# Separate landing buffer for batch 1's split K, and earlier half-swap of batch 1's Q and K, in the raw-Bass macaron kernel

A Trainium2 kernel in raw Bass, reviewed for correctness before it was run.

## The reference

~~~python
import numpy as np
import jax
import jax.numpy as jnp
def _softmax(x, axis=-1):
    return jax.nn.softmax(x, axis=axis)
def _gelu(x):
    return jax.nn.gelu(x, approximate=True)
def _silu(x):
    return jax.nn.silu(x)
def _sigmoid(x):
    return jax.nn.sigmoid(x)
def _layernorm(x, axis=-1, eps=1e-05):
    m = jnp.mean(x, axis=axis, keepdims=True)
    v = jnp.var(x, axis=axis, keepdims=True)
    return (x - m) / jnp.sqrt(v + eps)
def _scatter_add(tgt, idx, src, axis=0):
    return tgt.at[idx].add(src)
def _segment_sum(src, seg, n):
    return jax.ops.segment_sum(src, seg, n)
kernel_name = 'mk_macaron_d1_jaxref_r8_6ba0c9'
def setup_inputs(seed: int=0):
    np.random.seed(seed)
    _w = jnp.asarray
    def _L0_attn_setup():
        import jax, jax.numpy as jnp
        import numpy as np
        N_HEADS = 16
        ROPE_BASE = 10000.0
        def _rope(x):
            B, L, H, Dh = x.shape
            half = Dh // 2
            inv_freq = 1.0 / ROPE_BASE ** (jnp.arange(0, half, dtype=jnp.float32) / half)
            ang = jnp.arange(L, dtype=jnp.float32)[:, None] * inv_freq[None, :]
            cos = jnp.concatenate([jnp.cos(ang), jnp.cos(ang)], axis=-1).astype(x.dtype)
            sin = jnp.concatenate([jnp.sin(ang), jnp.sin(ang)], axis=-1).astype(x.dtype)
            cos = cos[None, :, None, :]
            sin = sin[None, :, None, :]
            x1, x2 = (x[..., :half], x[..., half:])
            rot = jnp.concatenate([-x2, x1], axis=-1)
            return x * cos + rot * sin
        key = jax.random.key(seed)
        k1, k2, k3 = jax.random.split(key, 3)
        B, L, D = (2, 256, 128)
        x = jax.random.normal(k1, (B, L, D), dtype=jnp.float32)
        w_qkv = jax.random.normal(k2, (3 * D, D), dtype=jnp.float32) * D ** (-0.5)
        w_out = jax.random.normal(k3, (D, D), dtype=jnp.float32) * D ** (-0.5)
        return {'x': x, 'w_qkv': w_qkv, 'w_out': w_out}
    _L0_attn_in = _L0_attn_setup()
    def _L0_ffn_setup():
        import jax, jax.numpy as jnp
        import numpy as np
        B, S, DIM = (4, 512, 128)
        BASE_COUPLING = 0.1
        NUM_CYCLES = 3
        def _gelu(x):
            return jax.nn.gelu(x, approximate=False)
        def _coupling_net(h, w1, b1, w2, b2, w3, b3, w4, b4):
            h = _gelu(h @ w1 + b1)
            h = _gelu(h @ w2 + b2)
            h = _gelu(h @ w3 + b3)
            return jax.nn.sigmoid(h @ w4 + b4)
        def _global_net(h, w1, b1, w2, b2, w3, b3):
            h = _gelu(h @ w1 + b1)
            h = _gelu(h @ w2 + b2)
            return jax.nn.sigmoid(h @ w3 + b3)
        def _twist(x):
            o_r, o_i, p_r, p_i = jnp.split(x, 4, axis=-1)
            return jnp.concatenate([p_r, -p_i, -o_r, o_i], axis=-1)
        key = jax.random.key(seed)
        ks = jax.random.split(key, 9)
        d = DIM
        def w(k, fan_in, fan_out):
            return jax.random.normal(k, (fan_in, fan_out), dtype=jnp.float32) / np.sqrt(fan_in).astype(np.float32)
        inp = {'x': jax.random.normal(ks[0], (B, S, d), dtype=jnp.float32)}
        cn_dims = [(d, d), (d, d // 2), (d // 2, d // 4), (d // 4, 1)]
        for i, (a, b) in enumerate(cn_dims):
            inp[f'cn_w{i + 1}'] = w(ks[1 + i], a, b)
            inp[f'cn_b{i + 1}'] = jnp.zeros((b,), dtype=jnp.float32)
        gc_dims = [(d, d // 2), (d // 2, d // 4), (d // 4, 1)]
        for i, (a, b) in enumerate(gc_dims):
            inp[f'gc_w{i + 1}'] = w(ks[5 + i], a, b)
            inp[f'gc_b{i + 1}'] = jnp.zeros((b,), dtype=jnp.float32)
        inp['adaptive_range'] = jnp.full((1,), 0.2, dtype=jnp.float32)
        return inp
    _L0_ffn_in = _L0_ffn_setup()
    _d = {'L0_attn_x': _L0_attn_in['x'], 'L0_attn_w_qkv': _L0_attn_in['w_qkv'], 'L0_attn_w_out': _L0_attn_in['w_out'], 'L0_ffn_cn_w1': _L0_ffn_in['cn_w1'], 'L0_ffn_cn_b1': _L0_ffn_in['cn_b1'], 'L0_ffn_cn_w2': _L0_ffn_in['cn_w2'], 'L0_ffn_cn_b2': _L0_ffn_in['cn_b2'], 'L0_ffn_cn_w3': _L0_ffn_in['cn_w3'], 'L0_ffn_cn_b3': _L0_ffn_in['cn_b3'], 'L0_ffn_cn_w4': _L0_ffn_in['cn_w4'], 'L0_ffn_cn_b4': _L0_ffn_in['cn_b4'], 'L0_ffn_gc_w1': _L0_ffn_in['gc_w1'], 'L0_ffn_gc_b1': _L0_ffn_in['gc_b1'], 'L0_ffn_gc_w2': _L0_ffn_in['gc_w2'], 'L0_ffn_gc_b2': _L0_ffn_in['gc_b2'], 'L0_ffn_gc_w3': _L0_ffn_in['gc_w3'], 'L0_ffn_gc_b3': _L0_ffn_in['gc_b3'], 'L0_ffn_adaptive_range': _L0_ffn_in['adaptive_range']}
    _x0 = _d['L0_attn_x']
    _d['L0_attn_x'] = jax.random.normal(jax.random.fold_in(jax.random.key(seed), 1), (8, 512, 128), dtype=_x0.dtype)
    del _x0
    return _d
def reference(L0_attn_x, L0_attn_w_qkv, L0_attn_w_out, L0_ffn_cn_w1, L0_ffn_cn_b1, L0_ffn_cn_w2, L0_ffn_cn_b2, L0_ffn_cn_w3, L0_ffn_cn_b3, L0_ffn_cn_w4, L0_ffn_cn_b4, L0_ffn_gc_w1, L0_ffn_gc_b1, L0_ffn_gc_w2, L0_ffn_gc_b2, L0_ffn_gc_w3, L0_ffn_gc_b3, L0_ffn_adaptive_range):
    def _L0_attn_ref(x, w_qkv, w_out):
        import jax, jax.numpy as jnp
        import numpy as np
        N_HEADS = 16
        ROPE_BASE = 10000.0
        def _rope(x):
            B, L, H, Dh = x.shape
            half = Dh // 2
            inv_freq = 1.0 / ROPE_BASE ** (jnp.arange(0, half, dtype=jnp.float32) / half)
            ang = jnp.arange(L, dtype=jnp.float32)[:, None] * inv_freq[None, :]
            cos = jnp.concatenate([jnp.cos(ang), jnp.cos(ang)], axis=-1).astype(x.dtype)
            sin = jnp.concatenate([jnp.sin(ang), jnp.sin(ang)], axis=-1).astype(x.dtype)
            cos = cos[None, :, None, :]
            sin = sin[None, :, None, :]
            x1, x2 = (x[..., :half], x[..., half:])
            rot = jnp.concatenate([-x2, x1], axis=-1)
            return x * cos + rot * sin
        B, L, D = x.shape
        H = N_HEADS
        Dh = D // H
        qkv = jnp.einsum('bld,ed->ble', x, w_qkv)
        q, k, v = jnp.split(qkv, 3, axis=-1)
        q = q.reshape(B, L, H, Dh)
        k = k.reshape(B, L, H, Dh)
        v = v.reshape(B, L, H, Dh)
        q = _rope(q)
        k = _rope(k)
        scale = 1.0 / jnp.sqrt(jnp.asarray(Dh, dtype=x.dtype))
        scores = jnp.einsum('blhd,bmhd->bhlm', q, k) * scale
        attn = jax.nn.softmax(scores, axis=-1)
        out = jnp.einsum('bhlm,bmhd->blhd', attn, v).reshape(B, L, D)
        return jnp.einsum('bld,ed->ble', out, w_out)
    def _L0_ffn_ref(x, cn_w1, cn_b1, cn_w2, cn_b2, cn_w3, cn_b3, cn_w4, cn_b4, gc_w1, gc_b1, gc_w2, gc_b2, gc_w3, gc_b3, adaptive_range):
        import jax, jax.numpy as jnp
        import numpy as np
        B, S, DIM = (4, 512, 128)
        BASE_COUPLING = 0.1
        NUM_CYCLES = 3
        def _gelu(x):
            return jax.nn.gelu(x, approximate=False)
        def _coupling_net(h, w1, b1, w2, b2, w3, b3, w4, b4):
            h = _gelu(h @ w1 + b1)
            h = _gelu(h @ w2 + b2)
            h = _gelu(h @ w3 + b3)
            return jax.nn.sigmoid(h @ w4 + b4)
        def _global_net(h, w1, b1, w2, b2, w3, b3):
            h = _gelu(h @ w1 + b1)
            h = _gelu(h @ w2 + b2)
            return jax.nn.sigmoid(h @ w3 + b3)
        def _twist(x):
            o_r, o_i, p_r, p_i = jnp.split(x, 4, axis=-1)
            return jnp.concatenate([p_r, -p_i, -o_r, o_i], axis=-1)
        global_context = x.mean(axis=1, keepdims=True)
        gf = _global_net(global_context, gc_w1, gc_b1, gc_w2, gc_b2, gc_w3, gc_b3)
        out = x
        for _ in range(NUM_CYCLES):
            tf = _coupling_net(out, cn_w1, cn_b1, cn_w2, cn_b2, cn_w3, cn_b3, cn_w4, cn_b4)
            combined = 0.7 * gf + 0.3 * tf
            coupling = BASE_COUPLING + adaptive_range * (combined - 0.5) * 2.0
            out = out + coupling * _twist(out)
        return out
    x = L0_attn_x
    x = x + 0.5 * _L0_ffn_ref(_layernorm(x, axis=-1), L0_ffn_cn_w1, L0_ffn_cn_b1, L0_ffn_cn_w2, L0_ffn_cn_b2, L0_ffn_cn_w3, L0_ffn_cn_b3, L0_ffn_cn_w4, L0_ffn_cn_b4, L0_ffn_gc_w1, L0_ffn_gc_b1, L0_ffn_gc_w2, L0_ffn_gc_b2, L0_ffn_gc_w3, L0_ffn_gc_b3, L0_ffn_adaptive_range)
    x = x + _L0_attn_ref(_layernorm(x, axis=-1), L0_attn_w_qkv, L0_attn_w_out)
    x = x + 0.5 * _L0_ffn_ref(_layernorm(x, axis=-1), L0_ffn_cn_w1, L0_ffn_cn_b1, L0_ffn_cn_w2, L0_ffn_cn_b2, L0_ffn_cn_w3, L0_ffn_cn_b3, L0_ffn_cn_w4, L0_ffn_cn_b4, L0_ffn_gc_w1, L0_ffn_gc_b1, L0_ffn_gc_w2, L0_ffn_gc_b2, L0_ffn_gc_w3, L0_ffn_gc_b3, L0_ffn_adaptive_range)
    return x
_drawn_inputs = setup_inputs
def setup_inputs(seed=0):
    import zlib
    import numpy as np
    out = dict(_drawn_inputs(seed))
    spreads = {'L0_ffn_cn_b1': (0.0, 0.8),
     'L0_ffn_cn_b2': (0.0, 2.0),
     'L0_ffn_cn_b3': (0.0, 2.0),
     'L0_ffn_gc_b1': (0.0, 2.0),
     'L0_ffn_gc_b2': (0.0, 2.0)}
    factors = {'L0_ffn_cn_w1': 7.024,
     'L0_ffn_cn_w2': 6.621,
     'L0_ffn_cn_w3': 5.711,
     'L0_ffn_cn_w4': 3.652,
     'L0_ffn_gc_w1': 64.0,
     'L0_ffn_gc_w2': 64.0,
     'L0_ffn_gc_w3': 8.0}
    for name, (base, spread) in spreads.items():
        noise = np.random.default_rng([zlib.crc32(name.encode()), seed]).standard_normal(out[name].shape)
        drawn = base * np.exp(spread * noise) if base else spread * noise
        out[name] = jnp.asarray(drawn.astype(out[name].dtype))
    for name, factor in factors.items():
        out[name] = (out[name] * factor).astype(out[name].dtype)
    return out
~~~

## The kernel before

This version passed the check below.

Parts that the change does not touch are left out, as marked.

~~~python
from contextlib import ExitStack
import concourse.bass as bass
from concourse import mybir
P = 128
F32 = mybir.dt.float32
BF16 = mybir.dt.bfloat16
ALU = mybir.AluOpType
ACT = mybir.ActivationFunctionType
AX_X = mybir.AxisListType.X
EPS = 1e-5
BASE_COUPLING = 0.1
GF_SHARE, TF_SHARE = 0.7, 0.3
CYCLES = 3
Q_PARTS = [0, 0, 0, 1, 1, 2]
K_PARTS = [0, 1, 2, 0, 1, 0]
TERMS = len(Q_PARTS)
def macaron_kernel(nc, x, w_qkv, w_out, cn, gc, adaptive_range, cos_t, sin_t, ident_t, out):
    B, S, D = x.shape
    H, DH = 16, D // 16
    T = S // P
    HP = H // 2
    HALF = H // 2
    PAIRS = HALF // 2
    G = B // 4
    HEAD_ROWS = TERMS * DH
    MAX_ROW = 2 * HEAD_ROWS
    ROWS = MAX_ROW + 6
    SCALE = float(DH) ** -0.5
    VC = 32
    (w1, b1, w2, b2, w3, b3, w4, b4), (g1, gb1, g2, gb2, g3, gb3) = cn, gc
    with ExitStack() as ctx:
        def sb(name, shape, dt=F32):
            return ctx.enter_context(nc.sbuf_tensor(name, shape, dt))
        def sem(name):
            return ctx.enter_context(nc.semaphore(name))
        ps = ctx.enter_context(nc.psum_tensor("ps", [P, 8, 512], F32))
# ... lines 37 to 54 left out
        cs = sb("cs", [P, G, 3, 4 * T])
        big = sb("big", [P, 8, T * S])
        by_group = big[:].rearrange("p (g j) (b s) -> p g j b s", g=G, b=4)
        xT, h1 = by_group[:, :, 0], by_group[:, :, 1]
        tmp = big[:].rearrange("p (g j) (b t d) -> p g j b t d", g=G, b=4, t=T)[:, :, 2]
        h2, h3 = by_group[:, :, 3, 0:2], by_group[:, :, 3, 2]
        wnat = big[:, 7, 3 * S:3 * S + 4 * D].rearrange("p (a d) -> p a d", a=4)
        probs = big
        xn = st[:, 0:2]
        ra, rb = st[:, 2].rearrange("p t d -> p (t d)"), st[:, 3].rearrange("p t d -> p (t d)")
        oT = st[:, 4:8].rearrange("p g t d -> p g (t d)")
        oT0 = sb("oT0", [P, S])
        first_parts = big[:, 1, :].bitcast(BF16).rearrange("p (k a s) -> p k a s", k=2, a=4)
        on, onT = sb("on", [P, T, D]), sb("onT", [P, S])
        xnT = sb("xnT", [P, 2, S])
        qkf, qksw = sb("qkf", [P, 2, S]), sb("qksw", [P, 2, S])
        rc, rd = sb("rc", [P, S]), sb("rd", [P, S])
        parts = sb("parts", [P, 2, 3, S], BF16)
        qst = sb("qst", [ROWS, 2, HP, S], BF16)
        kst = sb("kst", [ROWS, 2, HP, 2, S], BF16)
        orow = sb("orow", [3, S], BF16)
        vst = sb("vst", [P, 2, T, H, VC])
        nmax = sb("nmax", [P, 2, T, 2, PAIRS])
        nres = sb("nres", [P, T, 2, PAIRS])
        nparts = sb("nparts", [P, T, 2, 3, PAIRS], BF16)
        mrow = sb("mrow", [6 * PAIRS, S], BF16)
        rden = sb("rden", [P, T, H])
        S_ = {}
        for name in (
            "ident_in half_ready ln_var x_first x_in0 x_in1 x_in2 x_in3 w_in w1_in cst_in wc_in st_out setup_dve setup_pool vst_zero vst_one ones_dma ident_ready halves "
            "wT_ready wT_copied ln_stats ln_mv ln_rstd ln_out x_new first_q "
            "xn_ready xT_ready xnT_done q_ready q_done k_ready k_done v_ready v_done swapped rope_a rope_b "
            "rope_c part1 res1 part2 parts_ready fill_even0 fill_even1 fill0 fill1 st_ready st_used s_ready s_used "
            "exp_done pv_ready pv_used pv_step n1 nr1 n2 n3 maxT_ready maxT_done mrow_out0 mrow_out1 "
            "oT_ready oT_rden oT_used on_done onT_ready onT_done proj_ready proj_done kept0 kept1"
        ).split():
            S_[name] = sem(name)
        for g in range(G):
            for name in "T_ready T_copied L1_ready h1_done L2_ready h2_done L3_ready h3_done L4_ready th_done cs0 cs1 cs_ready mul_done upd_dve mul_pool upd_pool gh1_ready gh1_done gh2_ready gh2_done gth_ready gth_done s0_ready half_added".split():
                S_[name, g] = sem(f"{name}_{g}")
        def s(name, g=None):
            return S_[name] if g is None else S_[name, g]
        x_dram = x.rearrange("b (t p) d -> p b t d", p=P)
        out_dram = out.rearrange("b (t p) d -> p b t d", p=P)
        col = lambda v: v.rearrange("(p a) -> p a", a=1)
        def waits_for(eng, semaphore, count):
            if not isinstance(count, int) or count > 0:
                eng.wait_ge(semaphore, count)
        block = ctx.enter_context(nc.Block())
        WC_DMAS = 17
        SWAP_ROWS = PAIRS * DH // 2
        SWAPPED = [(r + SWAP_ROWS) % (2 * SWAP_ROWS) for r in range(2 * SWAP_ROWS)]
        LEAD = H - 4
        LN_CALLS = B // 2
        FILL = 16 * 2 * 2 * TERMS
# ... lines 110 to 112 left out
            with eng.Fori(1, B // 2 - 1) as j:
                for q in range(2):
                    iteration(2 * j + q, q, 2, B - 3)
            iteration(B - 2, (B - 2) % 2, B - 2, B - 2)
        def ahead(i, q, u):
            b, q, h = (i, q, u + LEAD) if u < H - LEAD else (i + 1, 1 - q, u - (H - LEAD))
            n = b * H + h
            if even_first(b):
                h = h // HALF * HALF + 2 * h % HALF + h % HALF // PAIRS
            return b, q, n, h
        def even_first(b):
            return isinstance(b, int) and b == 0
        def filled(batches):
            return FILL * batches - FILL // 2
        def maxima_on(first, last, u):
            return (first >= 0 and last <= B - 1) if u < H - LEAD else (first >= -1 and last <= B - 2)
        def output_T(g, q):
            return oT0[:] if g == 0 and q else oT[:, g]
        def last_heads(i, u):
            return isinstance(i, int) and i == B - 1 and u > H - LEAD
        OUTPUT_AT = {6: 0, 8: 1, 10: 2, 11: 3}
        def score_bank(i, u, mt):
            return mt if last_heads(i, u) else mt % 2
        def global_out(g, step):
            return ps[:, (g + step) % 2, 0:4]
        def coupling(g, k, a):
            v = cs[:, g, a:a + 2, k]
            return v.rearrange("p u t -> p t u").unsqueeze(3).to_broadcast([P, k.stop - k.start, 2, 32])
        @block.sync
        def _(sp):
            def load_x(pair):
                sp.dma_start(xs[:, 2 * pair:2 * pair + 2], x_dram[:, 2 * pair:2 * pair + 2])\
                    .then_inc(s(f"x_in{pair}"), 16)
            sp.dma_start(xs[:, 0], x_dram[:, 0]).then_inc(s("x_first"), 16)
            sp.dma_start(xs[:, 1], x_dram[:, 1]).then_inc(s("x_in0"), 16)
            sp.dma_start(ident[:], ident_t).then_inc(s("ident_in"), 16)
            sp.dma_start(w1s[:], w1).then_inc(s("w1_in"), 16)
            sp.dma_start(b1s[:], col(b1)).then_inc(s("w1_in"), 16)
            load_x(1)
            sp.wait_ge(s("setup_dve"), 1)
            jobs = [(w2s[:], w2), (g1s[:], g1), (g2s[:], g2), (g3s[:], g3),
                    (gb1s[:], col(gb1)), (gb2s[:], col(gb2)),
# ... lines 155 to 159 left out
            assert len(jobs) == WC_DMAS
            for dst, src in jobs:
                sp.dma_start(dst, src).then_inc(s("wc_in"), 16)
            load_x(2)
            load_x(3)
            sp.dma_start(wnat[:, 3], w_out).then_inc(s("w_in"), 16)
            for j in range(2):
                src = w_qkv[j * D:(j + 1) * D].rearrange("(f hp par d) c -> par f d hp c", f=2, par=2, d=DH)
                for par in range(2):
                    for f in range(2):
                        r = 64 * par + 32 * f
                        sp.dma_start(wnat[r:r + 32, j], src[par, f]).then_inc(s("w_in"), 16)
            sp.dma_start(wnat[:, 2], w_qkv[2 * D:3 * D]).then_inc(s("w_in"), 16)
            sp.dma_start(cosb[:], cos_t).then_inc(s("cst_in"), 16)
            sp.dma_start(sinb[:], sin_t).then_inc(s("cst_in"), 16)
            sp.wait_ge(s("setup_pool"), 1)
            for q in range(2):
                for par in range(2):
                    r = MAX_ROW + 3 * par
                    sp.dma_start(kst[r:r + 3, q, :, par, :], orow[:].unsqueeze(1).to_broadcast([3, HP, S]))\
                        .then_inc(s("ones_dma"), 16)
            def stack_part(q, half, k, part, source=parts, pars=(0, 1), count=None):
                pairs = slice(PAIRS * half, PAIRS * (half + 1))
                for par in pars:
                    for t in range(TERMS):
                        if (Q_PARTS, K_PARTS)[k][t] == part:
                            r = HEAD_ROWS * par + t * DH
                            p0 = 64 * par + PAIRS * DH * half
                            dst = kst[r:r + DH, q, pairs, par, :] if k else qst[r:r + DH, q, pairs, :]
                            sp.dma_start(dst, source[p0:p0 + PAIRS * DH, k, part, :])\
                                .then_inc(count or s(f"fill{half}"), 16)
            def fill(b, q, half):
                if half == 0:
                    sp.wait_ge(s("parts_ready"), 2 * b + 1)
                if not isinstance(b, int) or b >= 2:
                    stack_free(b, half)
                for k in range(2):
                    for part in range(3):
                        stack_part(q, half, k, part)
            def stack_free(b, half):
                sp.wait_ge(s("st_ready"), T * (H * (b - 2) + HALF * (half + 1)))
            def iteration(i, q, first, last):
                if first >= 0 and last <= B - 2:
                    fill(i + 1, 1 - q, 1)
                if first >= 0 and last <= B - 3:
                    fill(i + 2, q, 0)
            for part, (q_done, k_done) in enumerate(((3, "part1"), (5, "part2"), (7, "parts_ready"))):
                sp.wait_ge(s("first_q"), q_done)
                stack_part(0, 0, 0, part, first_parts, (0,), s("fill_even0"))
                sp.wait_ge(s(k_done), 1)
                stack_part(0, 0, 1, part, parts, (0,), s("fill_even0"))
            for half, par in ((0, 1), (1, 0), (1, 1)):
                for k in (1, 0):
                    for part in range(3):
                        stack_part(0, half, k, part, parts if k else first_parts, (par,),
                                   s(f"fill{half}") if par else s(f"fill_even{half}"))
            fill(1, 1, 0)
            pipeline(sp, iteration)
            for b in range(B):
                sp.wait_ge(s("x_new"), B + b + 1)
                sp.dma_start(out_dram[:, b], xs[:, b]).then_inc(s("st_out"), 16)
            sp.wait_ge(s("st_out"), 16 * B)
        @block.gpsimd
        def _(pool):
            nc.gpsimd.memset(minus_half[:], -0.5).then_inc(s("half_ready"), 1)
            def multiply(it, g):
                pool.wait_ge(s("cs_ready", g), it + 1)
                b, k = 4 * g + 3, slice(3 * T, 4 * T)
                for a in range(2):
                    last = nc.gpsimd.tensor_tensor(
                        tmp[:, g, 3, :, 64 * a:64 * a + 64].rearrange("p t (u d) -> p t u d", u=2),
                        st[:, b, :, 64 - 64 * a:128 - 64 * a].rearrange("p t (u d) -> p t u d", u=2),
                        coupling(g, k, a), ALU.mult)
                last.then_inc(s("mul_pool", g), 1)
            def update(it, g):
                multiply(it, g)
                pool.wait_ge(s("mul_pool", g), it + 1)
                nc.gpsimd.tensor_tensor(st[:, 4 * g + 3], st[:, 4 * g + 3], tmp[:, g, 3], ALU.add)\
                    .then_inc(s("upd_pool", g), 1)
            def invert(call, slots):
                pool.wait_ge(s("ln_var"), call + 1)
                nc.gpsimd.tensor_tensor(rstd[:, slots], var[:, slots], minus_half[:, slots], ALU.pow)\
                    .then_inc(s("ln_rstd"), 1)
            def cycles(n):
                with pool.Fori(0, CYCLES - 1) as c:
                    for g in range(G):
                        update(CYCLES * n + c, g)
            def rope_and_split(b, k):
                n = 2 * b + k - 1
                pool.wait_ge(s("q_done" if k == 0 else "k_done"), b + 1)
                nc.gpsimd.tensor_tensor(ra[:], qkf[:, k], cosb[:], ALU.mult).then_inc(s("rope_a"), 1)
                pool.wait_ge(s("swapped"), 1 if isinstance(b, int) and b == 0 else n + 2)
                nc.gpsimd.tensor_tensor(rb[:], qksw[:, k], sinb[:], ALU.mult).then_inc(s("rope_b"), 1)
                pool.wait_ge(s("rope_a"), n + 1)
                pool.wait_ge(s("rope_b"), n + 1)
                if not (isinstance(b, int) and 2 * b + k <= 2):
                    for half in range(2):
                        pool.wait_ge(s(f"fill{half}"), filled(b))
                nc.gpsimd.tensor_tensor(parts[:, k, 0], ra[:], rb[:], ALU.add).then_inc(s("part1"), 1)
                nc.gpsimd.tensor_tensor(rc[:], ra[:], rb[:], ALU.add).then_inc(s("rope_c"), 1)
                pool.wait_ge(s("rope_c"), n + 1)
                pool.wait_ge(s("part1"), n + 1)
                nc.gpsimd.tensor_tensor(parts[:, k, 1], rc[:], parts[:, k, 0], ALU.subtract).then_inc(s("part2"), 1)
                nc.gpsimd.tensor_tensor(rd[:], rc[:], parts[:, k, 0], ALU.subtract).then_inc(s("res1"), 1)
                pool.wait_ge(s("res1"), n + 1)
                pool.wait_ge(s("part2"), n + 1)
                nc.gpsimd.tensor_tensor(parts[:, k, 2], rd[:], parts[:, k, 1], ALU.subtract)\
                    .then_inc(s("parts_ready"), 1)
            def iteration(i, q, first, last):
                if first >= 0 and last <= B - 3:
                    invert(LN_CALLS + i + 2, slice(q, q + 1))
                    rope_and_split(i + 2, 0)
                    rope_and_split(i + 2, 1)
            nc.gpsimd.memset(vst[:].rearrange("p q t h c -> p (q t h c)"), 0.0).then_inc(s("vst_zero"), 1)
            pool.wait_ge(s("half_ready"), 1)
            kst_words = kst[:].rearrange("p q h e c -> p q (h e c)").bitcast(F32)
            for pair in range(LN_CALLS):
                invert(pair, slice(2 * pair, 2 * pair + 2))
                if pair == 1:
                    nc.gpsimd.memset(kst_words[:, 0], 0.0)
            pool.wait_ge(s("vst_zero"), 1)
            nc.gpsimd.memset(vst[:].rearrange("p q t h c -> p (q t h) c")[:, :, DH:DH + 1], 1.0)\
                .then_inc(s("vst_one"), 1)
            nc.gpsimd.memset(orow[:], 1.0)
            nc.gpsimd.memset(kst_words[:, 1], 0.0).then_inc(s("setup_pool"), 1)
            cycles(0)
            multiply(CYCLES - 1, 0)
# ... lines 287 to 301 left out
        def _(dve):
            nc.vector.memset(w3s[:], 0.0)
            nc.vector.memset(w4s[:], 0.0).then_inc(s("setup_dve"), 1)
            def token_stats(call, batches, slots):
                for src, k in zip(batches, range(slots.start, slots.stop)):
                    for t in range(T):
                        last = nc.vector.bn_stats(stats[:, k, t], src[:, t])
                if call is not None:
                    last.then_inc(s("ln_stats"), 1)
            def token_variance(call, slots):
# ... lines 312 to 315 left out
                dve.wait_ge(s("ln_mv"), call + 1)
                nc.vector.tensor_scalar(var[:, slots], mv[:, slots, :, 1], EPS, None, ALU.add)\
                    .then_inc(s("ln_var"), 1)
            def normalise_tokens(src, dst, slot, ready):
                for t in range(T):
                    last = nc.vector.tensor_scalar(dst[:, t], src[:, t], mv[:, slot, t, 0:1], rstd[:, slot, t:t + 1],
                                                   ALU.subtract, ALU.mult)
                last.then_inc(ready, 1)
            def pair_stats(n, pair):
                for b in (2 * pair, 2 * pair + 1):
                    if n == 0:
                        dve.wait_ge(s("x_first" if b == 0 else f"x_in{pair}"), 16)
                    token_stats((LN_CALLS + B) * n + pair if b % 2 else None, [xs[:, b]], slice(b, b + 1))
            def pair_variance(n, pair):
                call = (LN_CALLS + B) * n + pair
# ... lines 331 to 336 left out
            def halves():
                dve.wait_ge(s("wc_in"), 16 * WC_DMAS)
                nc.vector.tensor_scalar(ar_tf[:], ar[:], TF_SHARE, None, ALU.mult)
                nc.vector.tensor_scalar(ar_gf[:], ar[:], GF_SHARE, None, ALU.mult)
                nc.vector.tensor_scalar(b4h[:], b4s[:], 0.5, None, ALU.mult)
                nc.vector.tensor_scalar(gb3h[:], gb3s[:], 0.5, None, ALU.mult)
                nc.vector.tensor_copy(g3r[:], g3s[:].to_broadcast([32, P])).then_inc(s("halves"), 1)
            def couple(it, g):
                dve.wait_ge(s("th_done", g), it + 1)
                waits_for(dve, s("mul_pool", g), it)
                nc.vector.scalar_tensor_tensor(
                    cs[:, g, 0].rearrange("p (b t) -> p b t", b=4), th[:, g], ar_tf[:],
                    s0[:, 4 * g:4 * g + 4].unsqueeze(2).to_broadcast([P, 4, T]), ALU.mult, ALU.add)\
                    .then_inc(s("cs0", g), 1)
                dve.wait_ge(s("cs0", g), it + 1)
                nc.vector.tensor_copy(cs[:, g, 2], cs[:, g, 0])
                nc.vector.tensor_scalar(cs[:, g, 1], cs[:, g, 0], -1.0, None, ALU.mult).then_inc(s("cs_ready", g), 1)
                dve.wait_ge(s("cs_ready", g), it + 1)
            def multiply(g, k):
# ... lines 356 to 369 left out
            def add_half(v, b):
                x_b = xs[:, b].rearrange("p t d -> p (t d)")
                return nc.vector.scalar_tensor_tensor(x_b, v.rearrange("p t d -> p (t d)"), 0.5, x_b,
                                                      ALU.mult, ALU.add)
            def add_state(n, g):
                for k in range(4):
# ... lines 376 to 387 left out
            def cycles(n):
                for c in range(CYCLES - 1):
                    for g in range(G):
                        if c == 0:
                            dve.wait_ge(s("gth_done", g), n + 1)
                            nc.vector.tensor_scalar(s0[:, 4 * g:4 * g + 4], gth[:, 4 * g:4 * g + 4], ar_gf[:],
                                                    BASE_COUPLING, ALU.mult, ALU.add).then_inc(s("s0_ready", g), 1)
                            dve.wait_ge(s("s0_ready", g), n + 1)
                        update(CYCLES * n + c, g)
# ... lines 397 to 405 left out
            def split_max(b, half):
# ... lines 407 to 411 left out
                dve.wait_ge(s("n1"), n + 1)
                nc.vector.tensor_tensor(nres[:], m, nparts[:, :, :, 0], ALU.subtract).then_inc(s("nr1"), 1)
                dve.wait_ge(s("nr1"), n + 1)
                nc.vector.tensor_copy(nparts[:, :, :, 1], nres[:]).then_inc(s("n2"), 1)
                dve.wait_ge(s("n2"), n + 1)
                nc.vector.tensor_tensor(nparts[:, :, :, 2], nres[:], nparts[:, :, :, 1], ALU.subtract)\
                    .then_inc(s("n3"), 1)
            def normalise(i, lt):
                n = (i - 1) * T + lt
                dve.wait_ge(s("oT_ready"), n + 1)
                o = ps[:, 7, :].rearrange("p (h c) -> p h c", c=VC)
                nc.vector.reciprocal(rden[:, lt, :], o[:, :, DH]).then_inc(s("oT_rden"), 1)
                dve.wait_ge(s("oT_rden"), n + 1)
                waits_for(dve, s("onT_ready"), i - 1)
                nc.vector.tensor_tensor(on[:, lt].rearrange("p (h d) -> p h d", d=DH), o[:, :, 0:DH],
                                        rden[:, lt].unsqueeze(2).to_broadcast([P, H, DH]), ALU.mult)\
                    .then_inc(s("oT_used"), 1)
            def residual(i):
                dve.wait_ge(s("proj_ready"), i)
                nc.vector.tensor_tensor(batch_of(xs, i - 1), ps[:, 7, :], batch_of(xs, i - 1), ALU.add)\
                    .then_inc(s("proj_done"), 1)
            def batch_of(v, b):
                if isinstance(b, int):
                    return v[:, b].rearrange("p t d -> p (t d)")
                return v[:].rearrange("p b t d -> p (b t d)")[:, bass.ds(b * (T * D), T * D)]
            def swap(b, k):
                nc.vector.stream_shuffle(qksw[:, k], qkf[:, k], SWAPPED).then_inc(s("swapped"), 1)
            def iteration(i, q, first, last):
                a_on = first >= 0 and last <= B - 3
                b = i + 2
                tokens = batch_of(xs, b).rearrange("p (t d) -> p t d", t=T) if a_on else None
                for u in range(H):
                    s_on = maxima_on(first, last, u)
                    if a_on and u == 0:
                        token_stats(LN_CALLS + b, [tokens], slice(q, q + 1))
                    if a_on and u == 1:
                        dve.wait_ge(s("ln_stats"), LN_CALLS + b + 1)
                    if first >= 1 and u - 1 in OUTPUT_AT:
                        normalise(i, OUTPUT_AT[u - 1])
                    if s_on:
                        row_max(i, q, u, 0)
                    if a_on and u == 1:
                        token_variance(LN_CALLS + b, slice(q, q + 1))
                    if u == H - LEAD and first >= 0 and last <= B - 1:
                        split_max(i, 1)
                    if u == H - LEAD + HALF and first >= -1 and last <= B - 2:
                        split_max(i + 1, 0)
                    if first >= 1 and u == 15:
                        residual(i)
                    if (a_on or first == -1) and u in (5, 6):
                        dve.wait_ge(s("qk"[u - 5] + "_done"), b + 1)
                    if s_on:
                        row_max(i, q, u, 1)
                    if a_on and u == 1:
                        dve.wait_ge(s("ln_rstd"), LN_CALLS + b + 1)
                        waits_for(dve, s("xT_ready"), b - 1)
                        normalise_tokens(tokens, xn[:, q], q, s("xn_ready"))
                    if (a_on or first == -1) and u in (5, 6):
                        swap(b, u - 5)
                    if first >= B - 1 and last <= B - 1 and u == H - LEAD + 1:
                        next_tokens()
                    if first >= B and u == 13:
                        pair_normalise(1, LN_CALLS - 2)
            def next_tokens():
                dve.wait_ge(s("proj_done"), B - 2)
                for pair in range(LN_CALLS - 1):
                    pair_stats(1, pair)
                    pair_variance(1, pair)
                for pair in range(LN_CALLS // 2):
                    pair_normalise(1, pair)
# ... lines 482 to 488 left out
                normalise_tokens(xs[:, b], xn[:, b], b, s("xn_ready"))
            def rope_and_split_first_q():
                fa, fb, fc, fd = (xT[:, 0, j] for j in range(4))
                dve.wait_ge(s("cst_in"), 32)
                dve.wait_ge(s("k_done"), 1)
                swap(0, 1)
                dve.wait_ge(s("q_done"), 1)
                swap(0, 0)
                nc.vector.tensor_tensor(fa, qkf[:, 0], cosb[:], ALU.mult).then_inc(s("first_q"), 1)
                dve.wait_ge(s("swapped"), 2)
                nc.vector.tensor_tensor(fb, qksw[:, 0], sinb[:], ALU.mult).then_inc(s("first_q"), 1)
                dve.wait_ge(s("first_q"), 2)
                nc.vector.tensor_tensor(first_parts[:, 0, 0], fa, fb, ALU.add).then_inc(s("first_q"), 1)
                nc.vector.tensor_tensor(fc, fa, fb, ALU.add).then_inc(s("first_q"), 1)
                dve.wait_ge(s("first_q"), 4)
                nc.vector.tensor_tensor(first_parts[:, 0, 1], fc, first_parts[:, 0, 0], ALU.subtract)\
                    .then_inc(s("first_q"), 1)
                nc.vector.tensor_tensor(fd, fc, first_parts[:, 0, 0], ALU.subtract).then_inc(s("first_q"), 1)
                dve.wait_ge(s("first_q"), 6)
                nc.vector.tensor_tensor(first_parts[:, 0, 2], fd, first_parts[:, 0, 1], ALU.subtract).then_inc(s("first_q"), 1)
            for pair in range(0, LN_CALLS, 2):
                pair_stats(0, pair)
                pair_variance(0, pair)
                pair_stats(0, pair + 1)
                pair_normalise(0, pair)
                pair_variance(0, pair + 1)
                if pair == LN_CALLS - 2:
                    halves()
                pair_normalise(0, pair + 1)
            nc.vector.tensor_copy(ident_bf[:], ident[:]).then_inc(s("ident_ready"), 1)
            dve.wait_ge(s("halves"), 1)
            cycles(0)
# ... lines 521 to 525 left out
            first_normalise(0)
            multiply(0, 2)
            for k in range(1, 4):
                finish(0, 0, k)
            first_norm(1)
            rope_and_split_first_q()
            first_normalise(1)
            couple(CYCLES - 1, 1)
            for k in range(3):
                multiply(1, k)
            for k in range(4):
                finish(0, 1, k)
            dve.wait_ge(s("x_new"), B)
            pipeline(dve, iteration)
            iteration(B - 1, 1, B - 1, B - 1)
            dve.wait_ge(s("proj_done"), B - 1)
            token_stats(None, [xs[:, B - 2]], slice(B - 2, B - 1))
            iteration(B, 0, B, B)
            dve.wait_ge(s("proj_done"), B)
            last_call = 2 * LN_CALLS + B - 1
            token_stats(last_call, [xs[:, B - 1]], slice(B - 1, B))
            dve.wait_ge(s("ln_stats"), last_call + 1)
            token_variance(last_call, slice(B - 2, B))
            pair_normalise(1, LN_CALLS - 1)
            cycles(1)
# ... lines 551 to 557 left out
        def _(act):
            def evacuate(dst, src):
                return nc.scalar.activation(dst, src, ACT.Copy)
            def turned(it, g, ks=range(4), first=False):
                for k in ks:
                    act.wait_ge(s("T_ready", g), 4 * it + k + 1)
                    nc.scalar.activation(xT[:, g, k], ps[:, 4 * g + k, :], ACT.Copy,
                                         accum_out=gm[:, 4 * g + k:4 * g + k + 1] if first else None)\
                        .then_inc(s("T_copied", g), 1)
            def gelu1(it, g, ks):
# ... lines 568 to 643 left out
            def take_pv(i, q, u):
# ... lines 645 to 648 left out
                waits_for(act, s("oT_ready"), T * (b - (g == 0)))
                evacuate(output_T(g, (q if b is i else 1 - q)), ps[:, 6, :]).then_inc(s("pv_used"), 1)
            def take_side_work(i, q, u, first, last):
                if first >= 0 and last <= B - 3:
                    b = i + 2
                    if u == 2:
                        act.wait_ge(s("xT_ready"), b + 1)
                        evacuate(xnT[:, q], ps[:, 7, :]).then_inc(s("xnT_done"), 1)
                    if u in (3, 4):
                        k = u - 3
                        act.wait_ge(s("qk"[k] + "_ready"), b + 1)
                        waits_for(act, s("rope_b"), 2 * b - 2 + k)
                        evacuate(qkf[:, k], ps[:, 7, :]).then_inc(s("qk"[k] + "_done"), 1)
                if u == 5 and first >= 0 and last <= B - 1:
                    take_max(i, 1)
                if u == 13 and first >= -1 and last <= B - 2:
                    take_max(i + 1, 0)
                if u == 7 and first >= -1 and last <= B - 2:
                    act.wait_ge(s("v_ready"), i + 2)
                    evacuate(vst[:, 1 - q, :, :, 0:DH].rearrange("p t h d -> p (t h) d"),
                             ps[:, 7, :].rearrange("p (a d) -> p a d", d=DH)).then_inc(s("v_done"), 1)
                if u == 12 and first >= 1:
                    take_onT(i)
            def iteration(i, q, first, last):
                for u in range(H):
# ... lines 674 to 677 left out
                    if first >= 0 and last <= B - 1:
                        exps(i, u, (2, 3))
                    if u == 6 and first >= 0 and last <= B - 1:
                        max_rows(i, q, 1)
                    if u == 14 and first >= -1 and last <= B - 2:
                        max_rows(i + 1, 1 - q, 0)
                    if u % 4 == 3:
                        if (u > 3 and first >= 0 and last <= B - 1) or (u == 3 and first >= 1):
                            take_pv(i, q, u + 1)
            def take_onT(i):
                act.wait_ge(s("onT_ready"), i)
                waits_for(act, s("proj_ready"), i - 1)
                evacuate(onT[:], ps[:, 7, :]).then_inc(s("onT_done"), 1)
            def take_max(b, half):
                n = 2 * b + half
                act.wait_ge(s("maxT_ready"), n + 1)
                waits_for(act, s(f"mrow_out{1 - half}"), 16 * (b + half))
                evacuate(mrow[:], ps[0:6 * PAIRS, 7, 0:S // 2].bitcast(BF16)).then_inc(s("maxT_done"), 1)
            def max_rows(b, q, half):
                act.wait_ge(s("maxT_done"), 2 * b + half + 1)
                act.dma_start(qst[MAX_ROW:ROWS, q, PAIRS * half:PAIRS * (half + 1), :], mrow[:])\
                    .then_inc(s(f"mrow_out{half}"), 16)
            feed_forward(0)
            act.wait_ge(s("wT_ready"), 1)
            evacuate(wT[:].rearrange("p a c -> p (a c)"), ps[:, 1, :]).then_inc(s("wT_copied"), 1)
            gelu3(CYCLES - 1, 1)
            for b in range(2):
                act.wait_ge(s("xT_ready"), b + 1)
                evacuate(xnT[:, b], ps[:, 0, :]).then_inc(s("xnT_done"), 1)
                if b == 0:
                    tanh(CYCLES - 1, 1)
                for k in (1, 0) if b == 0 else (0, 1):
                    act.wait_ge(s("qk"[k] + "_ready"), b + 1)
                    if b == 1 and k == 0:
                        act.wait_ge(s("first_q"), 2)
                    if b == 1 and k == 1:
                        act.wait_ge(s("rope_b"), 1)
                    evacuate(qkf[:, k], ps[:, 1 - k, :]).then_inc(s("qk"[k] + "_done"), 1)
            pipeline(act, iteration)
            iteration(B - 1, 1, B - 1, B - 1)
# ... lines 718 to 722 left out
        def _(pe):
# ... lines 724 to 876 left out
            def side_work(i, q, u, first, last_i):
# ... lines 878 to 895 left out
                if u == 5 and first >= 0 and last_i <= B - 1:
                    waits_for(pe, s("k_done"), i + 3 if a_on else 0)
                    waits_for(pe, s("proj_done"), i - 1 if not a_on else 0)
                    turn_max(i, 1)
                if u == 7 and first >= -1 and last_i <= B - 2:
                    waits_for(pe, s("oT_used"), T * (i - 1) + 1 if c_on else 0)
                    waits_for(pe, s("k_done"), i + 3 if a_on else 0)
                    waits_for(pe, s("maxT_done"), 2 * i + 2 if first >= 0 else 0)
                    for t in range(T):
# ... lines 905 to 923 left out
                if c_on and u == 14:
                    pe.wait_ge(s("onT_done"), i)
                    waits_for(pe, s("maxT_done"), 2 * i + 3 if last_i <= B - 2 else 0)
                    for t in range(T):
# ... lines 928 to 930 left out
                if u == 13 and first >= -1 and last_i <= B - 2:
                    waits_for(pe, s("onT_done"), i if c_on else 0)
                    pe.wait_ge(s("v_done"), i + 2)
                    turn_max(i + 1, 0)
# ... lines 935 to 959 left out
            for b in range(2):
# ... lines 961 to 970 left out
                for k in (1, 0) if b == 0 else (0, 1):
                    nc.tensor.matmul(ps[:, 1 - k, :], wT[:, k], xnT[:, b], start=True, stop=True)\
                        .then_inc(s("qk"[k] + "_ready"), 1)
            pe.wait_ge(s("th_done", 1), CYCLES)
            pe.wait_ge(s("ident_ready"), 1)
# ... lines 976 to 984 left out
_INS = ['L0_attn_x', 'L0_attn_w_qkv', 'L0_attn_w_out',
# ... lines 986 to 989 left out
def shape_constants(S, D, H):
# ... lines 991 to 996 left out
    cos = np.tile(np.repeat(np.concatenate([cos, cos]), H // 4, axis=0), (4, 1))
    sin = np.tile(np.repeat(np.concatenate([-sin, sin]), H // 4, axis=0), (4, 1))
    return (np.ascontiguousarray(cos), np.ascontiguousarray(sin), np.eye(128, dtype=np.float32))
def kernel(**inputs):
# ... lines 1001 to 1006 left out
    def give(name, a):
        arrays[name] = a
        return nc.dram_tensor(name, a.shape, _mybir.dt.from_np(a.dtype), kind="ExternalInput").ap()
    for name in _INS:
        args.append(give(f"in_{name}_dram", _np.ascontiguousarray(inputs[name])))
    B, S, D = inputs['L0_attn_x'].shape
    tables = [give(f"in_{n}_dram", a) for n, a in zip(("cos", "sin", "ident"), shape_constants(S, D, 16))]
    out = nc.dram_tensor("out_0_dram", (B, S, D), _mybir.dt.float32, kind="ExternalOutput").ap()
# ... lines 1015 to 1018 left out
~~~

## The change

The change lets Pool rotate and split batch 1's K while batch 0's parts are still being copied into the score stacks. The three bf16 parts go into `second_k_parts`, a view over the storage of `on` and `onT`, which attention first needs in iteration 1. With nothing left to overwrite, batch 1 drops its wait for batch 0's stack fills. VectorE performs both batch 1 swaps just before the pipeline instead of inside iteration -1, so the batch 1 fills can start sooner.

~~~diff
--- before.py
+++ after.py
@@ -63,10 +63,12 @@
         xn = st[:, 0:2]
         ra, rb = st[:, 2].rearrange("p t d -> p (t d)"), st[:, 3].rearrange("p t d -> p (t d)")
         oT = st[:, 4:8].rearrange("p g t d -> p g (t d)")
         oT0 = sb("oT0", [P, S])
-        first_parts = big[:, 1, :].bitcast(BF16).rearrange("p (k a s) -> p k a s", k=2, a=4)
-        on, onT = sb("on", [P, T, D]), sb("onT", [P, S])
+        on_both = sb("on_both", [P, 2 * S])
+        on, onT = on_both[:, 0:S].rearrange("p (t d) -> p t d", t=T), on_both[:, S:2 * S]
+        first_q_parts = big[:, 1, 0:3 * S // 2].bitcast(BF16).rearrange("p (a s) -> p a s", a=3)
+        second_k_parts = on_both[:, 0:3 * S // 2].bitcast(BF16).rearrange("p (a s) -> p a s", a=3)
         xnT = sb("xnT", [P, 2, S])
         qkf, qksw = sb("qkf", [P, 2, S]), sb("qksw", [P, 2, S])
         rc, rd = sb("rc", [P, S]), sb("rd", [P, S])
         parts = sb("parts", [P, 2, 3, S], BF16)
@@ -121,8 +123,10 @@
                 h = h // HALF * HALF + 2 * h % HALF + h % HALF // PAIRS
             return b, q, n, h
         def even_first(b):
             return isinstance(b, int) and b == 0
+        def parts_of(b, k):
+            return second_k_parts if k == 1 and isinstance(b, int) and b == 1 else parts[:, k]
         def filled(batches):
             return FILL * batches - FILL // 2
         def maxima_on(first, last, u):
             return (first >= 0 and last <= B - 1) if u < H - LEAD else (first >= -1 and last <= B - 2)
@@ -177,26 +181,26 @@
                 for par in range(2):
                     r = MAX_ROW + 3 * par
                     sp.dma_start(kst[r:r + 3, q, :, par, :], orow[:].unsqueeze(1).to_broadcast([3, HP, S]))\
                         .then_inc(s("ones_dma"), 16)
-            def stack_part(q, half, k, part, source=parts, pars=(0, 1), count=None):
+            def stack_part(q, half, k, part, source, pars=(0, 1), count=None):
                 pairs = slice(PAIRS * half, PAIRS * (half + 1))
                 for par in pars:
                     for t in range(TERMS):
                         if (Q_PARTS, K_PARTS)[k][t] == part:
                             r = HEAD_ROWS * par + t * DH
                             p0 = 64 * par + PAIRS * DH * half
                             dst = kst[r:r + DH, q, pairs, par, :] if k else qst[r:r + DH, q, pairs, :]
-                            sp.dma_start(dst, source[p0:p0 + PAIRS * DH, k, part, :])\
+                            sp.dma_start(dst, source[p0:p0 + PAIRS * DH, part, :])\
                                 .then_inc(count or s(f"fill{half}"), 16)
             def fill(b, q, half):
                 if half == 0:
                     sp.wait_ge(s("parts_ready"), 2 * b + 1)
                 if not isinstance(b, int) or b >= 2:
                     stack_free(b, half)
                 for k in range(2):
                     for part in range(3):
-                        stack_part(q, half, k, part)
+                        stack_part(q, half, k, part, parts_of(b, k))
             def stack_free(b, half):
                 sp.wait_ge(s("st_ready"), T * (H * (b - 2) + HALF * (half + 1)))
             def iteration(i, q, first, last):
                 if first >= 0 and last <= B - 2:
@@ -204,15 +208,15 @@
                 if first >= 0 and last <= B - 3:
                     fill(i + 2, q, 0)
             for part, (q_done, k_done) in enumerate(((3, "part1"), (5, "part2"), (7, "parts_ready"))):
                 sp.wait_ge(s("first_q"), q_done)
-                stack_part(0, 0, 0, part, first_parts, (0,), s("fill_even0"))
+                stack_part(0, 0, 0, part, first_q_parts, (0,), s("fill_even0"))
                 sp.wait_ge(s(k_done), 1)
-                stack_part(0, 0, 1, part, parts, (0,), s("fill_even0"))
+                stack_part(0, 0, 1, part, parts[:, 1], (0,), s("fill_even0"))
             for half, par in ((0, 1), (1, 0), (1, 1)):
                 for k in (1, 0):
                     for part in range(3):
-                        stack_part(0, half, k, part, parts if k else first_parts, (par,),
+                        stack_part(0, half, k, part, parts[:, 1] if k else first_q_parts, (par,),
                                    s(f"fill{half}") if par else s(f"fill_even{half}"))
             fill(1, 1, 0)
             pipeline(sp, iteration)
             for b in range(B):
@@ -245,26 +249,27 @@
                     for g in range(G):
                         update(CYCLES * n + c, g)
             def rope_and_split(b, k):
                 n = 2 * b + k - 1
+                dst = parts_of(b, k)
                 pool.wait_ge(s("q_done" if k == 0 else "k_done"), b + 1)
                 nc.gpsimd.tensor_tensor(ra[:], qkf[:, k], cosb[:], ALU.mult).then_inc(s("rope_a"), 1)
                 pool.wait_ge(s("swapped"), 1 if isinstance(b, int) and b == 0 else n + 2)
                 nc.gpsimd.tensor_tensor(rb[:], qksw[:, k], sinb[:], ALU.mult).then_inc(s("rope_b"), 1)
                 pool.wait_ge(s("rope_a"), n + 1)
                 pool.wait_ge(s("rope_b"), n + 1)
-                if not (isinstance(b, int) and 2 * b + k <= 2):
+                if not (isinstance(b, int) and b < 2):
                     for half in range(2):
                         pool.wait_ge(s(f"fill{half}"), filled(b))
-                nc.gpsimd.tensor_tensor(parts[:, k, 0], ra[:], rb[:], ALU.add).then_inc(s("part1"), 1)
+                nc.gpsimd.tensor_tensor(dst[:, 0], ra[:], rb[:], ALU.add).then_inc(s("part1"), 1)
                 nc.gpsimd.tensor_tensor(rc[:], ra[:], rb[:], ALU.add).then_inc(s("rope_c"), 1)
                 pool.wait_ge(s("rope_c"), n + 1)
                 pool.wait_ge(s("part1"), n + 1)
-                nc.gpsimd.tensor_tensor(parts[:, k, 1], rc[:], parts[:, k, 0], ALU.subtract).then_inc(s("part2"), 1)
-                nc.gpsimd.tensor_tensor(rd[:], rc[:], parts[:, k, 0], ALU.subtract).then_inc(s("res1"), 1)
+                nc.gpsimd.tensor_tensor(dst[:, 1], rc[:], dst[:, 0], ALU.subtract).then_inc(s("part2"), 1)
+                nc.gpsimd.tensor_tensor(rd[:], rc[:], dst[:, 0], ALU.subtract).then_inc(s("res1"), 1)
                 pool.wait_ge(s("res1"), n + 1)
                 pool.wait_ge(s("part2"), n + 1)
-                nc.gpsimd.tensor_tensor(parts[:, k, 2], rd[:], parts[:, k, 1], ALU.subtract)\
+                nc.gpsimd.tensor_tensor(dst[:, 2], rd[:], dst[:, 1], ALU.subtract)\
                     .then_inc(s("parts_ready"), 1)
             def iteration(i, q, first, last):
                 if first >= 0 and last <= B - 3:
                     invert(LN_CALLS + i + 2, slice(q, q + 1))
@@ -457,17 +462,17 @@
                     if u == H - LEAD + HALF and first >= -1 and last <= B - 2:
                         split_max(i + 1, 0)
                     if first >= 1 and u == 15:
                         residual(i)
-                    if (a_on or first == -1) and u in (5, 6):
+                    if a_on and u in (5, 6):
                         dve.wait_ge(s("qk"[u - 5] + "_done"), b + 1)
                     if s_on:
                         row_max(i, q, u, 1)
                     if a_on and u == 1:
                         dve.wait_ge(s("ln_rstd"), LN_CALLS + b + 1)
                         waits_for(dve, s("xT_ready"), b - 1)
                         normalise_tokens(tokens, xn[:, q], q, s("xn_ready"))
-                    if (a_on or first == -1) and u in (5, 6):
+                    if a_on and u in (5, 6):
                         swap(b, u - 5)
                     if first >= B - 1 and last <= B - 1 and u == H - LEAD + 1:
                         next_tokens()
                     if first >= B and u == 13:
@@ -497,16 +502,16 @@
                 nc.vector.tensor_tensor(fa, qkf[:, 0], cosb[:], ALU.mult).then_inc(s("first_q"), 1)
                 dve.wait_ge(s("swapped"), 2)
                 nc.vector.tensor_tensor(fb, qksw[:, 0], sinb[:], ALU.mult).then_inc(s("first_q"), 1)
                 dve.wait_ge(s("first_q"), 2)
-                nc.vector.tensor_tensor(first_parts[:, 0, 0], fa, fb, ALU.add).then_inc(s("first_q"), 1)
+                nc.vector.tensor_tensor(first_q_parts[:, 0], fa, fb, ALU.add).then_inc(s("first_q"), 1)
                 nc.vector.tensor_tensor(fc, fa, fb, ALU.add).then_inc(s("first_q"), 1)
                 dve.wait_ge(s("first_q"), 4)
-                nc.vector.tensor_tensor(first_parts[:, 0, 1], fc, first_parts[:, 0, 0], ALU.subtract)\
+                nc.vector.tensor_tensor(first_q_parts[:, 1], fc, first_q_parts[:, 0], ALU.subtract)\
                     .then_inc(s("first_q"), 1)
-                nc.vector.tensor_tensor(fd, fc, first_parts[:, 0, 0], ALU.subtract).then_inc(s("first_q"), 1)
+                nc.vector.tensor_tensor(fd, fc, first_q_parts[:, 0], ALU.subtract).then_inc(s("first_q"), 1)
                 dve.wait_ge(s("first_q"), 6)
-                nc.vector.tensor_tensor(first_parts[:, 0, 2], fd, first_parts[:, 0, 1], ALU.subtract).then_inc(s("first_q"), 1)
+                nc.vector.tensor_tensor(first_q_parts[:, 2], fd, first_q_parts[:, 1], ALU.subtract).then_inc(s("first_q"), 1)
             for pair in range(0, LN_CALLS, 2):
                 pair_stats(0, pair)
                 pair_variance(0, pair)
                 pair_stats(0, pair + 1)
@@ -534,8 +539,11 @@
             for k in range(3):
                 multiply(1, k)
             for k in range(4):
                 finish(0, 1, k)
+            for k in range(2):
+                dve.wait_ge(s("qk"[k] + "_done"), 2)
+                swap(1, k)
             dve.wait_ge(s("x_new"), B)
             pipeline(dve, iteration)
             iteration(B - 1, 1, B - 1, B - 1)
             dve.wait_ge(s("proj_done"), B - 1)
@@ -686,9 +694,9 @@
                             take_pv(i, q, u + 1)
             def take_onT(i):
                 act.wait_ge(s("onT_ready"), i)
                 waits_for(act, s("proj_ready"), i - 1)
-                evacuate(onT[:], ps[:, 7, :]).then_inc(s("onT_done"), 1)
+                evacuate(onT, ps[:, 7, :]).then_inc(s("onT_done"), 1)
             def take_max(b, half):
                 n = 2 * b + half
                 act.wait_ge(s("maxT_ready"), n + 1)
                 waits_for(act, s(f"mrow_out{1 - half}"), 16 * (b + half))
~~~

## The check

The check is the build for the chip, then a run in the instruction-level simulator with its race detector on. The run must end, and the outputs must be finite and agree with the reference within bounds. The ways it can end:

A. it passes
B. a data race: two accesses to the same memory (SBUF, PSUM or DRAM) that nothing orders, a PSUM bank conflict among them
C. a semaphore race: a wait that different increments can meet, or an increment or clear that is not ordered with a wait and can change what the wait sees
D. deadlock or hang: instructions wait on each other for ever, whether the build finds the cycle, the simulator stops, or the run times out
E. NaN or inf turns up in an output or on the way
F. wrong values: finite, but they differ from the reference by more than the check allows
G. a read of memory that was never written or still holds another tile's data, or an access out of bounds
H. the build refuses the kernel: no space, an operand or instruction that the hardware rules do not allow, or a check of the builder such as low-precision accumulation
I. the chip stops the program with an error

## The review, before the run

**Shapes and layout.** `on_both` takes the 1024 fp32 words per partition that `on` and `onT` took before. `second_k_parts` uses 768 of them, which is 3 x 512 bf16. `first_q_parts` covers the same bytes that `first_parts[:, 0, 0:3]` covered. `stack_part` lost its `k` index, and every caller now passes a three-dimensional view. Safe.

**Choice of buffer.** `parts_of(1, 1)` is used by `rope_and_split(1, 1)`, `fill(1, 1, 0)` and SP's `fill(i + 1, 1 - q, 1)`. The last needs `i` to be the integer 0. The visible `Fori(1, B // 2 - 1)` starts at batch 2, so earlier iterations should be unrolled. Safe.

**`on`/`onT` reuse.** `normalise(1, 0)` is the first overwrite, behind `oT_ready`. PE signals that in iteration 1, after it needed batch 1's stacks for its scores in iteration 0 (heads 0 and 8 at u = 4 and 12). `take_onT` comes later still. Both batch 1 fills have been read out by then. Safe, given that PE waits for the full fill counts in the omitted lines.

**Swaps.** The order stays (0,1), (0,0), (1,0), (1,1), so Pool's `n + 2` waits of 3 and 4 still match. `swap(1, 1)` overwrites `qksw[:, 1]` after `k_done` reaches 2. ScalarE reaches that only after `rope_b >= 1`, so Pool's read is finished. ScalarE's batch 1 evacuations need nothing that VectorE does after the swaps, so no cycle appears.

**Pool scratch.** `ra`, `rb` and `rc` are covered by the `rope_c`, `part1`, `part2` and `res1` waits. `rd` is rewritten only behind the next call's `rope_c` and `part1` waits, as in steady state.

**`parts[:, 1]` at batch 2.** Pool waits for `fill0` and `fill1` at `filled(2)` = 576, which is 192 + 384. The even fills precede `q_done` 3 through PE. Safe.

**Fill semaphores: least trust.** FILL is 16·2·2·6 = 384. Batch 0 adds 12 x 16 = 192 to each of `fill0` and `fill1`; its even rows count on `fill_even0` and `fill_even1`. Batch 1 adds 384 to each of `fill0` and `fill1`. PE must wait for 192 before batch 0's odd heads.

The old (1,1) call waited for `fill0` and `fill1` to reach `filled(1)` = 192 before it could signal `parts_ready` 3. SP's `fill(1, 1, 0)` waits for `sp.wait_ge(s("parts_ready"), 2 * b + 1)`, which is 3. That wait therefore also kept batch 1's increments behind all of batch 0's. Later batches keep this property through `filled(b)`.

The new condition `if not (isinstance(b, int) and b < 2)` removes it. `parts_ready` 3 now follows from `k_done` 2, `swapped` 4 and Pool's own arithmetic. None of these depends on batch 0's odd DMAs finishing, or on PE having passed its 192 waits. SP may issue `fill(1, 1, 0)`, then `fill(1, 1, 1)` with no further wait, while batch 0's DMAs are in flight.

Eleven batch 0 increments (176) plus one from batch 1 also make 192. PE could then read a `qst` or `kst` row that has not landed. The Trainium skill's DMA page warns of this: two DMAs in flight on one semaphore can meet the earlier one's count, and one queue does not order completions. Separating the data buffer does not separate the semaphore.

The kernel elsewhere avoids partial DMA counts: `x_first`, `x_in0` to `x_in3`, and the `fill_even` pair are all split. The counter-argument is that all these fills use SP's queue. A detector that orders one queue's DMAs would accept the count. The old code hints at that: it has no visible wait on `fill_even1`, whose DMAs read `parts[:, 1]`, though an omitted Pool line may have one.

**Numerics.** The arithmetic is unchanged.

A 33%, B 6%, C 55%, D 2%, E 0.5%, F 1%, G 1%, H 1%, I 0.5%.

Forecast: C

## The result

The version failed with a semaphore race.

~~~text
SemaphoreRace: SP (I-150) increments semaphore 147:fill0 from 192 to 208 and is not ordered after PE (I-4462)'s wait for it >= 192, which can be met by SP (I-113) (incremented it to 16), SP (I-114) (incremented it to 32), SP (I-115) (incremented it to 48), SP (I-116) (incremented it to 64), SP (I-117) (incremented it to 80), SP (I-118) (incremented it to 96), SP (I-119) (incremented it to 112), SP (I-120) (incremented it to 128), SP (I-121) (incremented it to 144), SP (I-122) (incremented it to 160), SP (I-123) (incremented it to 176), SP (I-124) (incremented it to 192) and also by SP (I-114) (incremented it to 32), SP (I-115) (incremented it to 48), SP (I-116) (incremented it to 64), SP (I-117) (incremented it to 80), SP (I-118) (incremented it to 96), SP (I-119) (incremented it to 112), SP (I-120) (incremented it to 128), SP (I-121) (incremented it to 144), SP (I-122) (incremented it to 160), SP (I-123) (incremented it to 176), SP (I-124) (incremented it to 192) and this update: on hardware the wait may pass after either.
~~~

## The repair

A later version passed the same check. Against the failing version:

~~~diff
--- before.py
+++ after.py
@@ -191,18 +191,20 @@
                             p0 = 64 * par + PAIRS * DH * half
                             dst = kst[r:r + DH, q, pairs, par, :] if k else qst[r:r + DH, q, pairs, :]
                             sp.dma_start(dst, source[p0:p0 + PAIRS * DH, part, :])\
                                 .then_inc(count or s(f"fill{half}"), 16)
             def fill(b, q, half):
                 if half == 0:
                     sp.wait_ge(s("parts_ready"), 2 * b + 1)
                 if not isinstance(b, int) or b >= 2:
                     stack_free(b, half)
+                if isinstance(b, int) and b == 1:
+                    sp.wait_ge(s("s_ready"), 2 * (HALF * half + PAIRS) + 1)
                 for k in range(2):
                     for part in range(3):
                         stack_part(q, half, k, part, parts_of(b, k))
             def stack_free(b, half):
                 sp.wait_ge(s("st_ready"), T * (H * (b - 2) + HALF * (half + 1)))
             def iteration(i, q, first, last):
                 if first >= 0 and last <= B - 2:
                     fill(i + 1, 1 - q, 1)
                 if first >= 0 and last <= B - 3:
~~~

## Why

**The fault.** `fill0` counts the DMAs of every batch, and the change removed the only visible order between those of batch 0 and those of batch 1.

Batch 0's odd heads of half 0 put 2 operands x 6 terms = 12 DMAs on `fill0`, each adding 16, so the total is 192. PE waits for `>= 192`. `fill(1, 1, 0)` then adds to the same semaphore.

SP's instruction numbers count out from the loop `for half, par in ((0, 1), (1, 0), (1, 1)):`.
- I-113 to I-124 are the 12 DMAs on `fill0`, as the message lists them.
- I-125 to I-136 are the 12 on `fill_even1`.
- I-137 to I-148 are the 12 on `fill1`.
- I-149 is the wait `sp.wait_ge(s("parts_ready"), 2 * b + 1)`, which is for 3.
- I-150 is the first DMA of batch 1, taking `fill0` from 192 to 208.

**What held before.** `rope_and_split(1, 1)` took the branch guarded by `2 * b + k <= 2`, since 3 is not at most 2. Pool therefore waited for `fill0` and `fill1` to reach `filled(1)` = 384 - 192 = 192 before it gave `parts_ready` 3. SP needed that 3 before any batch 1 DMA. All 12 of batch 0 had landed by then, so no batch 1 increment could stand in for one of them. A wait written to protect `parts[:, 1]` was also keeping the count honest.

**What the change did.** Batch 1's K moved to `second_k_parts`, and the guard became `b < 2`. The data hazard is gone, so the wait looks needless. But in the visible lines `parts_ready` 3 now follows from `q_done`, `k_done`, `swapped` and Pool's own work, with no wait on batch 0's fills. The DMAs I-114 to I-124 plus I-150 are also 12 x 16 = 192, with I-113 still in flight. This is the second set in the message.

The text "from 192 to 208" shows that in the simulated run batch 0's increments came first. The objection is to an order that nothing enforces.

**The repair.** The line `sp.wait_ge(s("s_ready"), 2 * (HALF * half + PAIRS) + 1)`, under `b == 1`, is the whole repair. With `HALF` 8 and `PAIRS` 4 it waits for 9 in half 0 and 25 in half 1.

`ahead` puts batch 0's even heads first in each half, so positions 4 and 12 are the first odd heads. If PE gives `s_ready` twice per head, as the formula implies, 8 or 24 increments cover the heads before. The next one comes from the first odd head, whose scores PE can start only after its wait for 192. PE's lines are not shown, so this placement is inferred.

On that reading SP issues batch 1's DMAs after PE has passed the wait, and only batch 0 can meet it. That is a cure: it adds the missing order. It leaves Pool's removed wait removed, so the K arithmetic can still run early. The fill now waits for PE.

**Not involved.** The `on_both` alias, `first_q_parts`, the new `source` argument and the moved swaps stay as they are in the passing version.

**Not settled.** The report names `fill0` only. `fill(1, 1, 1)` has no wait of its own in the failing version, so `fill1` is exposed in the same way if PE's wait on it, which is not shown, is also for 192. The repair guards both halves, and half 0 alone was not run.

## On a chip

It could do harm on a chip: PE might start an odd head of batch 0 while a row of `qst` or `kst` is still on its way, and give wrong scores without an error. The Trainium skill's page "DMA: Bandwidth & Descriptors" says that completion is not FIFO per issuing engine, and reports stale data on trn2 when two in-flight DMAs shared a semaphore. Whether batch 0's DMAs would really still be in flight that late is not shown.

## The review in hindsight

The forecast was right. The deciding step was to ask what else the deleted Pool wait ordered: "That wait therefore also kept batch 1's increments behind all of batch 0's." The sum that follows, eleven batch 0 increments plus one from batch 1, is the message's second set exactly.

One doubt was left open. The review allowed that "A detector that orders one queue's DMAs would accept the count". The message lists I-114 to I-124 without I-113, all issued by SP, so for this wait's count it takes no order of the increments from the common queue. The DMA rule the review had already cited pointed the same way. The lack of a visible wait on `fill_even1` in the old code was weak support for the doubt, since, as the review noted, Pool lines are left out.

## What to carry to other kernels

When a change gives a buffer its own storage and drops the wait that guarded the old one, list everything that wait ordered, semaphore counts included. If two batches of DMAs add to one semaphore, check that the second batch is issued only after the first batch's total has been reached or every waiter for it has passed. Common issue from one queue does not give that order; in this repair it came from a wait on progress that the consumer appears to signal after its own wait.
